# A change to a kernel

A Trainium2 kernel in raw Bass. Each change is traced through the code before it is run; then its result is given, and at the end why.

## The inputs

From the reference program:

~~~python
kernel_name = 'mk_decoder_preln_d2_seqx_r4_00baa5'
~~~

The reference program's inputs, by name, type and shape:

~~~text
x: float32 [2, 1024, 256]
ctx_768: float32 [2, 154, 192]
L0_attn_w_q: float32 [16, 16]
L0_attn_b_q: float32 [16, 16]
L0_attn_phi_q: float32 [16, 16]
L0_attn_w_k: float32 [16, 16]
L0_attn_b_k: float32 [16, 16]
L0_attn_phi_k: float32 [16, 16]
L0_attn_w_v: float32 [16, 16]
L0_attn_b_v: float32 [16, 16]
L0_attn_w_out: float32 [256]
L0_attn_b_out: float32 [256]
L0_xattn_ln1_g: float32 [256]
L0_xattn_ln1_b: float32 [256]
L0_xattn_ln2_g: float32 [192]
L0_xattn_ln2_b: float32 [192]
L0_xattn_Wq: float32 [256, 256]
L0_xattn_bq: float32 [256]
L0_xattn_Wk: float32 [192, 256]
L0_xattn_bk: float32 [256]
L0_xattn_Wv: float32 [192, 256]
L0_xattn_bv: float32 [256]
L0_xattn_Wo: float32 [256, 256]
L0_xattn_bo: float32 [256]
L0_ffn_gate_weight: float32 [8, 256]
L0_ffn_e_score_correction_bias: float32 [8]
L0_ffn_gate_proj: float32 [8, 128, 256]
L0_ffn_up_proj: float32 [8, 128, 256]
L0_ffn_down_proj: float32 [8, 256, 128]
L1_attn_q_w: float32 [256, 256]
L1_attn_q_b: float32 [256]
L1_attn_k_w: float32 [256, 256]
L1_attn_k_b: float32 [256]
L1_attn_v_w: float32 [256, 512]
L1_attn_v_b: float32 [512]
L1_attn_g_w: float32 [256, 512]
L1_attn_g_b: float32 [512]
L1_attn_o_w: float32 [512, 256]
L1_attn_o_b: float32 [256]
L1_xattn_Wq: float32 [256, 512]
L1_xattn_Wk: float32 [192, 512]
L1_xattn_Wv: float32 [192, 512]
L1_xattn_Wo: float32 [512, 256]
L1_xattn_bo: float32 [256]
L1_ffn_k0: bool [512, 1024]
L1_ffn_k1: bool [1024, 1024]
L1_ffn_k2: bool [1024, 256]
L1_ffn_s0: float32 []
L1_ffn_s1: float32 []
L1_ffn_s2: float32 []
~~~

## The kernel

This version passes the check below. Parts that the changes do not touch are left out, as marked.

~~~python
from contextlib import ExitStack
import itertools
import math
import numpy as np
import concourse.bass as bass
from concourse import mybir
from concourse.alu_op_type import AluOpType as ALU
ACT = mybir.ActivationFunctionType
F32 = mybir.dt.float32
F16 = mybir.dt.float16
BF16 = mybir.dt.bfloat16
U8 = mybir.dt.uint8
U32 = mybir.dt.uint32
AX_X = mybir.AxisListType.X
P = 128
B, S, D = 2, 1024, 256
NT = B * S // P
# ... lines 18 to 22 left out
CURVE = STEP * STEP / 2.0
# ... lines 24 to 43 left out
        self.eng, self.sem, self.base, self.seen = eng, sem, 0, 0
# ... lines 45 to 47 left out
    def link(self, ins):
        self.mark(ins)
        self.eng.wait_ge(self.sem, self.base + self.seen)
    def enter(self, i, per):
        self.before = self.base + self.seen
        self.base, self.seen, self.per = self.before + i * per, 0, per
    def leave(self, n):
        assert self.seen == self.per, (self.seen, self.per)
        self.base, self.seen = self.before + n * self.per, 0
def wait(eng, sem, n):
    if not (isinstance(n, int) and n <= 0):
        eng.wait_ge(sem, n)
# ... lines 60 to 77 left out
def table_attention(nc, x, ins, early):
    with ExitStack() as ctx:
        sb = lambda n, s, d=F32: ctx.enter_context(nc.sbuf_tensor(f"t_{n}", s, d))
        signals = ctx.enter_context(Signals(nc))
        sem = lambda n: signals.new(f"t_{n}")
        ps = lambda n, s, d=F32: ctx.enter_context(nc.psum_tensor(f"t_{n}", s, d))
        ident = sb("ident", [P, P])
# ... lines 85 to 107 left out
        quarter, half = sb("quarter", [P, 1]), sb("half", [P, 1])
# ... lines 109 to 129 left out
        GROUPS = QUADS // 2
# ... lines 131 to 186 left out
        def _(g):
# ... lines 188 to 202 left out
            def mask(slot):
                at = 4 * slot % RING
                g.wait_ge(stepped, AT[("exp", exps_for(slot), None)] + 1)
                for c in DIAGONAL[slot % SLOTS]:
                    blk = pT[:, at:at + 4, c:c + P]
                    last = g.affine_select(out=blk, in_=blk, compare_op=ALU.is_ge, fill=0.0, base=0,
                                           pattern=[[0, 4], [1, P]], channel_multiplier=-1)
# ... lines 210 to 217 left out
        def _(v):
# ... lines 219 to 321 left out
            def post_v(n):
                b, heads = n // 2, slice(8 * (n % 2), 8 * (n % 2) + 8)
# ... lines 324 to 346 left out
            def pre_o(n):
                t0, tiles, c0, wide = place_of(n)
# ... lines 349 to 356 left out
            def post_o(n):
                t0, tiles, c0, wide = place_of(n)
# ... lines 359 to 455 left out
        def _(a):
# ... lines 457 to 473 left out
            def exp_step(e):
# ... lines 475 to 480 left out
                a.activation(pT[:, at:at + 3, :].rearrange("p a s -> p (a s)"), sc[s % 2][:], ACT.Exp,
                             scale=CURVE * CURVE / math.sqrt(2 * DH)).then_inc(stepped, 1)
# ... lines 483 to 634 left out
CTX, CK = 154, 192
# ... lines 636 to 639 left out
class Rows:
    RING = 4
    def __init__(self, nc, ctx, signals, name, x, room):
        sb = lambda n, s, d=F32: ctx.enter_context(nc.sbuf_tensor(f"{name}_{n}", s, d))
# ... lines 644 to 652 left out
        self.s_c, self.var_ready, self.rs_ready, self.nm_ready, self.xh_ready, self.xn_ready, self.turned, self.xT_ready = (
            sem(n) for n in ("s_c", "var_ready", "rs_ready", "nm_ready", "xh_ready", "xn_ready", "turned", "xT_ready"))
# ... lines 655 to 717 left out
    def copy(self, a, t, d):
        a.wait_ge(self.turned, t + 1)
        a.copy(self.tile(t), d.rearrange("p (c k) -> p c k", c=4)).then_inc(self.xT_ready, 1)
class Opening:
# ... lines 722 to 728 left out
        self.ident = room[:, 1280:1280 + P]
        self.made, self.var_ready, self.rs_ready, self.nm_ready, self.normed, self.x_turned, self.x_high, self.x_split = (
            sem(n) for n in ("made", "var_ready", "rs_ready", "nm_ready", "normed", "x_turned", "x_high", "x_split"))
    def constants(self, g, own):
        own.link(g.memset(self.sm[:, 5, :], -0.5))
        own.link(g.memset(self.ident, 0.0))
        g.affine_select(out=self.ident, in_=self.ident, compare_op=ALU.not_equal, fill=1.0, base=0,
                        pattern=[[-1, P]], channel_multiplier=1).then_inc(self.made, 1)
# ... lines 737 to 779 left out
        sb = lambda n, s, d=F32: ctx.enter_context(nc.sbuf_tensor(f"ce_{n}", s, d))
        self.room = sb("room", [P, 2 * B * CTX + 8 * D])
        two = lambda n0, n: self.room[:, n0:n0 + 2 * n].rearrange("p (c n) -> p c n", c=2)
# ... lines 783 to 806 left out
class Keys:
# ... lines 808 to 813 left out
        sb = lambda n, s, d=F32: ctx.enter_context(nc.sbuf_tensor(f"ck_{n}", s, d))
# ... lines 815 to 822 left out
    def borrow(self, ahead, cT, psum):
        full = ahead.xT.bitcast(F32)[:]
        two = lambda k: full[:, k].rearrange("p (c n) -> p c n", c=2)
        four = lambda k: full[:, k].rearrange("p (c n) -> p c n", c=4)
        self.wk, self.wv, self.wqT, self.wo = two(0), two(1), four(2), four(3)
        parts = ahead.w16[:].rearrange("p a b n -> p (a b n)")
# ... lines 829 to 833 left out
        self.v16 = [t[:, 0:n].rearrange("p (c n) -> p c n", c=4) for t in (ahead.bhi, ahead.b16)]
        self.bo = ahead.bhi.bitcast(F32)[0:self.LO_ROW + 1, 640:640 + D]
        self.bo16, self.pick = ahead.b16[:, 1280:1280 + D], ahead.b16[:, 1536:1536 + P]
        self.ident = ahead.ident
# ... lines 838 to 850 left out
    def identity(self, g, own):
        own.link(g.memset(self.ident[:], 0.0))
        g.affine_select(out=self.ident[:], in_=self.ident[:], compare_op=ALU.not_equal, fill=1.0, base=0,
                        pattern=[[-1, P]], channel_multiplier=1).then_inc(self.made, 1)
# ... lines 855 to 874 left out
    def high_of(self, a, n):
        src, parts, gain = self.inputs[n]
# ... lines 877 to 880 left out
    def low_of(self, v, n):
        src, parts, gain = self.inputs[n]
# ... lines 883 to 904 left out
    def step_high(self, a, i):
# ... lines 906 to 909 left out
        else:
            ps, parts, gain = self.target(i)
            a.mul(parts[0], ps, gain).then_inc(self.high_set, 1)
    def step_low(self, v, i):
        kind, c = self.STEPS[i]
        if kind != "k":
            ps, parts, gain = self.target(i)
            v.wait_ge(self.high_set, self.split_upto((kind, c)))
            v.scalar_tensor_tensor(parts[1], ps, gain, parts[0], ALU.mult, ALU.subtract).then_inc(self.used, 1)
    def step_product(self, t_, i):
        mm = t_.matmul
# ... lines 921 to 955 left out
def single_attention(nc, x, ins, lent, keys, ahead, early, routes):
# ... lines 957 to 959 left out
    CHUNKS = ((0, P), (P, P), (2 * P, B * CTX - 2 * P))
    LO = Keys.LO_ROW
    THREE = ((0, 0), (0, 1), (1, 0))
    with ExitStack() as ctx:
        sb = lambda n, s, d=F32: ctx.enter_context(nc.sbuf_tensor(f"c0_{n}", s, d))
        signals = ctx.enter_context(Signals(nc))
        sem = lambda n: signals.new(f"c0_{n}")
        ps = lambda n, s, d=F32: ctx.enter_context(nc.psum_tensor(f"c0_{n}", s, d))
# ... lines 968 to 974 left out
        k16, v16 = sb("k16", [P, 2, 2, B * CTX], F16), sb("v16", [P, 2, 2, B * CTX], F16)
# ... lines 976 to 988 left out
        psx, pss, pst, pso, extra = ps("psx", [P, 512]), ps("pss", [P, 2, 512]), ps("pst", [P, 512]), ps("pso", [P, 512]), ps("extra", [P, 512])
        keys.borrow(ahead, early.cT, ps("keys", [P, 2, 512]))
        ident = keys.ident
# ... lines 992 to 1010 left out
        INPUTS = [(t_[0:r, c], p_[0:r, :, c]) for t_, p_ in ((early.wk, wk16), (early.wv, wv16)) for c, r in ((0, P), (1, CK - P))]
        INPUTS += [(early.wqT, wqT16[:]), (early.wo, wo16[:])]
        KV = [(kfull, k16, 0, c) for c in range(2)] + [(vfull, v16, 1, c) for c in range(2)]
# ... lines 1014 to 1016 left out
        def inside(p):
            return 0 <= p < PAIRS
        def two(a):
            return a.rearrange("p (b k) -> p b k", b=B)
        def tokens(k):
            c0, n = CHUNKS[k]
# ... lines 1023 to 1071 left out
        def _(v):
# ... lines 1073 to 1094 left out
            def input_low(n):
                src, parts = INPUTS[n]
# ... lines 1097 to 1102 left out
            def kv_low(n):
                src, parts, _, c = KV[n]
# ... lines 1105 to 1227 left out
        def _(a):
            def input_high(n):
                src, parts = INPUTS[n]
# ... lines 1231 to 1242 left out
            def kv(n):
                dst, parts, j, c = KV[n]
# ... lines 1245 to 1336 left out
        def _(t_):
            mm = t_.matmul
# ... lines 1339 to 1472 left out
def headed_attention(nc, x, ins, keys, signs, rows, opening):
    NH, SLOTS = Keys.NH, Keys.SLOTS
    SCALE = (512 // NH) ** -0.5
    BANKS = ((0, 2, 4), (1, 3, 5), (6, 7))
    ORDER = (6, 1, 0, 3, 2, 7, 4, 5)
    FIRST = (2, 0, 1)
    GROUPS = ((1, 4, 8), (0, 0, 4), (0, 8, 10))
    with ExitStack() as ctx:
        sb = lambda n, s, d=F32: ctx.enter_context(nc.sbuf_tensor(f"c1_{n}", s, d))
        signals = ctx.enter_context(Signals(nc))
        sem = lambda n: signals.new(f"c1_{n}")
        ps = lambda n, s, d=F32: ctx.enter_context(nc.psum_tensor(f"c1_{n}", s, d))
# ... lines 1485 to 1489 left out
        ident = opening.ident
        psx, psq, pss, pst, pso = ps("psx", [P, 512]), ps("psq", [P, 512]), ps("pss", [P, 3, 512]), ps("pst", [P, 2, 512]), ps("pso", [P, 512])
        s_v, s_g = sem("s_v"), sem("s_g")
        q_ready, q_copied, max_ready, exp_done = (sem(n) for n in ("q_ready", "q_copied", "max_ready", "exp_done"))
# ... lines 1494 to 1500 left out
        def inside(t):
            return 0 <= t < NT
# ... lines 1503 to 1531 left out
        def _(v):
# ... lines 1533 to 1556 left out
            def p_low(t, j):
                if inside(t):
                    q = t % 2
                    bank, a, b = GROUPS[j]
# ... lines 1561 to 1602 left out
        def _(a):
# ... lines 1604 to 1627 left out
            def high_p(t, j):
                if inside(t):
                    q = t % 2
                    bank, b0, b1 = GROUPS[j]
# ... lines 1632 to 1653 left out
        def _(t_):
            mm = t_.matmul
# ... lines 1656 to 1669 left out
            def score(t):
                if inside(t):
                    b, q = t // TB, t % 2
                    t_.wait_ge(q_copied, t + 1)
                    for n, h in enumerate(ORDER):
# ... lines 1675 to 1678 left out
                        k, c0 = next((k, CTX * hs.index(h)) for k, hs in enumerate(BANKS) if h in hs)
# ... lines 1680 to 1684 left out
            def turn_p(t, j):
                if inside(t):
                    bank, a, b = GROUPS[j]
# ... lines 1688 to 1721 left out
NE = 8
WSCALE = 64.0
NBLK, BT = 4, 512
class Lent:
    def __init__(self, nc, ctx, signals):
        sb = lambda n, s, d=F32: ctx.enter_context(nc.sbuf_tensor(f"gw_{n}", s, d))
        self.raw = sb("raw", [P, 3, 2048])
        self.parts = [sb(n, [P, 2, 2048], F16) for n in ("gate", "up", "down")]
        self.landed = [signals.new(f"gw_landed{j}") for j in range(3)]
        self.high_done, self.low_done = signals.new("gw_high_done"), signals.new("gw_low_done")
        self.id16 = sb("id16", [P, P], F16)
        self.limit, self.after = sb("limit", [P, NE]), sb("after", [P, NE, NE])
        self.cwT, self.pick = sb("cwT", [P, B * S], F16), sb("pick", [P, NE, P], F16)
        self.made = signals.new("gw_made")
    def constants(self, g, own):
# ... lines 1737 to 1740 left out
        g.affine_select(out=self.id16[:], in_=self.id16[:], compare_op=ALU.not_equal, fill=1.0, base=0,
                        pattern=[[-1, P]], channel_multiplier=1).then_inc(self.made, 1)
        g.iota(self.limit[:], [[-1, NE]], base=2, channel_multiplier=0, allow_small_or_imprecise_dtypes=True).then_inc(self.made, 1)
        g.affine_select(out=self.after[:], in_=self.after[:], compare_op=ALU.is_gt, fill=0.0, base=0,
                        pattern=[[-1, NE], [1, NE]], channel_multiplier=0).then_inc(self.made, 1)
        own.link(g.affine_select(out=self.pick[:], in_=self.pick[:], compare_op=ALU.not_equal, fill=1.0 / WSCALE, base=0,
                                 pattern=[[-1, NE], [0, P]], channel_multiplier=1))
        g.affine_select(out=self.pick[:], in_=self.pick[:], compare_op=ALU.not_equal, fill=1.0 / WSCALE, base=-NE,
                        pattern=[[-1, NE], [0, P]], channel_multiplier=1).then_inc(self.made, 1)
# ... lines 1750 to 1772 left out
        sb = lambda n, s, d=F32: ctx.enter_context(nc.sbuf_tensor(f"mr_{n}", s, d))
# ... lines 1774 to 1835 left out
        two = sc[:].rearrange("p t (g k) -> p t g k", k=2)
# ... lines 1837 to 1850 left out
def experts(nc, x, ins, lent, ahead, routes):
    with ExitStack() as ctx:
        sb = lambda n, s, d=F32: ctx.enter_context(nc.sbuf_tensor(f"m_{n}", s, d))
        signals = ctx.enter_context(Signals(nc))
        sem = lambda n: signals.new(f"m_{n}")
        ps = lambda n, s, d=F32: ctx.enter_context(nc.psum_tensor(f"m_{n}", s, d))
# ... lines 1857 to 1859 left out
        id16, cwT, pick = lent.id16, lent.cwT, lent.pick
# ... lines 1861 to 1894 left out
        def _(v):
            own = Tally(v, s_v)
            L = own.link
            def product(n):
                k = n % 2
                v.wait_ge(silu_done, n + 1)
                v.wait_ge(u_ready, n + 1)
                if n >= 2:
                    v.wait_ge(parts_done, n - 1)
                L(v.tensor_tensor(h[:, k, :], sg[:, k, :], psu[:, k, :], ALU.mult))
                v.tensor_tensor(h[:, k, :], h[:, k, :], psc[:, 0, :], ALU.mult).then_inc(h_ready, 1)
# ... lines 1906 to 1942 left out
        def _(a):
            a.wait_ge(made, 1)
            a.activation(warm[:], warm[:], ACT.Silu)
            def gate(n):
# ... lines 1947 to 1949 left out
                a.activation(sg[:, n % 2, :], psg[:, n % 2, :], ACT.Silu, scale=1.0 / WSCALE).then_inc(silu_done, 1)
            def high(n):
# ... lines 1952 to 1954 left out
                a.copy(hp[:, n % 3, 0, :], h[:, n % 2, :]).then_inc(hi_done, 1)
# ... lines 1956 to 1978 left out
        def _(t_):
            mm = t_.matmul
            t_.wait_ge(lent.made, 5)
            def gate_up(n):
# ... lines 1983 to 1998 left out
                mm(psc[:, 0, :], pick[:, e, :], cwT[:, BT * b:BT * b + BT], start=True, stop=True).then_inc(u_ready, 1)
# ... lines 2000 to 2014 left out
            for n in range(2, NBLK * NE + 2):
# ... lines 2016 to 2032 left out
                if (b, e) == (NBLK - 1, 0):
                    t_.wait_ge(routes.xT_ready, NT)
                ahead.on_tensor(t_, (b, e), turned_ps)
HR, KD, VD = 16, 16, 32
HV = HR * VD
VC = VD + 1
GAIN = 64.0
MID = P // 2
def tables():
    f = np.float32
    half = (f(1.0) / np.power(f(10000.0), np.linspace(0.0, 1.0, KD // 2, dtype=f))).astype(f)
# ... lines 2044 to 2060 left out
class Ahead:
# ... lines 2062 to 2065 left out
        sb = lambda n, s, d=F32: ctx.enter_context(nc.sbuf_tensor(f"ra_{n}", s, d))
# ... lines 2067 to 2071 left out
        self.ident = sb("ident", [P, P])
# ... lines 2073 to 2089 left out
        self.last = room[:, 4096:4096 + 1536]
        self.brow = room[:, 5632:5632 + D]
    def load(self, sp, ins):
        sp.dma_start(self.rawo, ins["L1_attn_o_w"].rearrange("(c p) n -> p c n", p=P)).then_inc(self.s_o, 16)
        n = 0
        for nm, w in (("q", 256), ("k", 256), ("v", 512), ("g", 512)):
            sp.dma_start(self.raw[:, :, n:n + w], ins[f"L1_attn_{nm}_w"].rearrange("(c p) n -> p c n", p=P)).then_inc(self.s_w, 16)
            sp.dma_start(self.last[:, n:n + w], ins[f"L1_attn_{nm}_w"][D - 1:D].broadcast_to((P, w))).then_inc(self.s_last, 16)
            n += w
        for row in (0, self.LO_ROW):
            sp.dma_start(self.brow[row:row + 1], ins["L1_attn_o_b"].unsqueeze(0)).then_inc(self.s_b, 16)
        n = 0
        sp.wait_ge(self.s_w, 4 * 16)
        for nm, w in (("q", 256), ("k", 256), ("v", 512), ("g", 512)):
            sp.dma_start(self.raw[P - 1:P, 1, n:n + w], ins[f"L1_attn_{nm}_b"].unsqueeze(0)).then_inc(self.s_row, 16)
# ... lines 2105 to 2107 left out
    def constants(self, g, own):
# ... lines 2109 to 2113 left out
        g.affine_select(out=self.ident[:], in_=self.ident[:], compare_op=ALU.not_equal, fill=1.0, base=0,
                        pattern=[[-1, P]], channel_multiplier=1).then_inc(self.made, 1)
    def fold(self, g, j):
        c = slice(512 * j, 512 * j + 512)
# ... lines 2118 to 2121 left out
    def power(self, g, n):
        t = slice(*self.SPANS[n])
# ... lines 2124 to 2128 left out
    def spread(self, v, own, n):
        t = slice(*self.SPANS[n])
        sm, L = self.sm, own.link
        me, mo, qe, qo = (self.st[:, t, k] for k in (1, 4, 2, 5))
        v.wait_ge(own.sem, own.base + own.seen)
# ... lines 2134 to 2146 left out
    def turn(self, t_, t, ps):
        t_.wait_ge(self.normed, t + 1)
        wait(t_, self.ready, t)
        for c in range(2):
            last = t_.transpose(ps[:, P * c:P * c + P], self.xn[:, t % 2, P * c:P * c + P], self.ident[:])
        last.then_inc(self.turned, 1)
    def high(self, a, t, ps):
        a.wait_ge(self.turned, t + 1)
        a.copy(self.xT[:, 0:2, P * t:P * t + P], ps[:, 0:2 * P].rearrange("p (c k) -> p c k", c=2)).then_inc(self.high_done, 1)
# ... lines 2156 to 2159 left out
    def weights(self, j):
        c = slice(512 * j, 512 * j + 512)
        return self.raw[:, :, c], self.w16[:, 0, :, c], self.w16[:, 1, :, c]
    def weights_high(self, a, j, n):
# ... lines 2164 to 2168 left out
        a.mul(hi, raw, GAIN).then_inc(self.w_high, 1)
    def weights_low(self, v, j, n):
        raw, hi, lo = self.weights(j)
        v.wait_ge(self.w_high, n)
        v.scalar_tensor_tensor(lo, raw, GAIN, hi, ALU.mult, ALU.subtract).then_inc(self.w_split, 1)
    def on_vector(self, v, own, event, added, ps):
        L = own.link
        heads = lambda a: a.rearrange("p c (h d) -> p c h d", h=HR)
        if event == (0, 3):
            v.wait_ge(self.o_high, 1)
            v.scalar_tensor_tensor(self.wo16[:, 1], self.rawo, GAIN, self.wo16[:, 0], ALU.mult, ALU.subtract).then_inc(self.o_split, 1)
        if event == (0, 7):
# ... lines 2181 to 2183 left out
            L(v.tensor_reduce(mean, heads(self.raw[:, :, 512:1024]), AX_X, ALU.add))
            L(v.tensor_scalar(self.mean[:], self.mean[:], 1.0 / VD, None, ALU.mult))
        if event == (1, 3):
            mean = self.mean[:].rearrange("p (c h) -> p c h", c=2)
            vals = heads(self.raw[:, :, 512:1024])
            v.tensor_tensor(vals, vals, mean.unsqueeze(3).broadcast_to((P, 2, HR, VD)), ALU.subtract).then_inc(self.centred, 1)
# ... lines 2190 to 2192 left out
        if event == (1, 7):
            r = slice(self.LO_ROW, self.LO_ROW + 1)
            v.wait_ge(self.b_high, 2)
            v.scalar_tensor_tensor(self.b16[r, 0:D], self.brow[r], GAIN, self.bhi[r, 0:D], ALU.mult, ALU.subtract).then_inc(self.b_ready, 1)
# ... lines 2197 to 2222 left out
    def on_scalar(self, a, event, ps):
        if event == (0, 2):
            a.wait_ge(self.s_o, 16)
            a.mul(self.wo16[:, 0], self.rawo, GAIN).then_inc(self.o_high, 1)
# ... lines 2227 to 2230 left out
        if event == (1, 5):
            a.wait_ge(self.s_b, 2 * 16)
            a.wait_ge(self.made, 3)
            r = slice(self.LO_ROW, self.LO_ROW + 1)
            a.mul(self.bhi[r, 0:D], self.brow[r], GAIN).then_inc(self.b_high, 1)
            a.mul(self.b16[0:1, 0:D], self.brow[0:1], GAIN).then_inc(self.b_high, 1)
# ... lines 2237 to 2244 left out
def retention(nc, x, ins, ahead, opening):
    with ExitStack() as ctx:
        sb = lambda n, s, d=F32: ctx.enter_context(nc.sbuf_tensor(f"r_{n}", s, d))
        signals = ctx.enter_context(Signals(nc))
        sem = lambda n: signals.new(f"r_{n}")
        ps = lambda n, s, d=F32: ctx.enter_context(nc.psum_tensor(f"r_{n}", s, d))
        psq, psv = ps("psq", [P, 512]), ps("psv", [P, 512])
        ptr = ps("ptr", [P, 512])
        pss = ps("pss", [P, 2, 512])
        pso = ps("pso", [P, 2, 512])
        psd = ps("psd", [P, 512])
        xT, w16, wo16, b16, one16 = ahead.xT, ahead.w16, ahead.wo16, ahead.b16, ahead.one16
# ... lines 2257 to 2270 stand in the diff
        z = sb("z", [P, HV])
# ... lines 2272 to 2281 stand in the diff
            return 0 <= t < NT
        def upto(eng, s, n):
            if n > 0:
                eng.wait_ge(s, min(n, NT))
        STEPS = range(-2, NT + 3)
# ... lines 2287 to 2289 left out
        def _(sp):
            for dst, nm in ((rfloor, "floor"), (keep, "keep")):
                sp.dma_start(dst[:], ins["ret_" + nm]).then_inc(s_norm, 16)
            for some, done in ((slice(1, 3), s_next), (slice(3, TB), s_tab), (slice(0, 1), s_tab)):
                for dst, nm in ((rcos, "cos"), (rsin, "sin")):
                    sp.dma_start(dst[:, some], ins["ret_" + nm][:, some]).then_inc(done, 16)
# ... lines 2296 to 2308 stand in the diff
                if inside(t):
                    g.wait_ge(lo_done, 2 * t + j + 1)
                    for part in range(2):
                        blk = att[:, t % 2, part, 2 * j:2 * j + 2].rearrange("p h g m -> p (h g) m")
# ... lines 2313 to 2327 stand in the diff
                    g.wait_ge(centred, t + 1)
                    g.tensor_tensor(sm[:, q, 2, :], sm[:, q, 1, :], ahead.sm[:, 4, 0:1].broadcast_to((P, HR)), ALU.pow).then_inc(pow_done, 1)
            for s in STEPS:
# ... lines 2331 to 2337 stand in the diff
        def _(v):
            own = Tally(v, s_v)
            L = own.link
            ahead.statistics(v, own, 12, NT)
            ahead.spread(v, own, 2)
            def low(t, j):
                if inside(t):
                    v.wait_ge(hi_done, 2 * t + j + 1)
                    v.tensor_tensor(att[:, t % 2, 1, 2 * j:2 * j + 2].rearrange("p h g m -> p (h g m)"), pss[:].rearrange("p j m -> p (j m)"),
                                    att[:, t % 2, 0, 2 * j:2 * j + 2].rearrange("p h g m -> p (h g m)"), ALU.subtract).then_inc(lo_done, 1)
            def values_low(t):
# ... lines 2349 to 2356 stand in the diff
            def x_center(t):
                if inside(t) and t >= FIRST:
                    ahead.center(v, t)
            def gate(t):
                if inside(t):
                    q = t % 2
                    heads = psv[:].rearrange("p (h d) -> p h d", h=HR)
                    v.wait_ge(silu_done, t + 1)
                    L(v.tensor_tensor(heads, heads, cen[:, q, :, 0:VD], ALU.mult))
                    v.wait_ge(pow_done, t + 1)
                    wait(v, z_turned, t)
                    v.tensor_tensor(z[:].rearrange("p (h d) -> p h d", h=HR), heads,
                                    sm[:, q, 2, :].unsqueeze(2).broadcast_to((P, HR, VD)), ALU.mult).then_inc(z_ready, 1)
            def centre(t):
                if inside(t):
# ... lines 2372 to 2375 left out
                    L(v.scalar_tensor_tensor(low_, cen[:, q, :, VD], EPS, cen[:, q, :, VD], ALU.mult, ALU.mult))
# ... lines 2377 to 2380 left out
                    v.scalar_tensor_tensor(var, var, 1.0 / VD, low_, ALU.mult, ALU.add).then_inc(centred, 1)
            def rotate(t):
                if inside(t):
                    q, c = t % 2, t % TB
                    pair = lambda a: a.rearrange("p (n k) -> p n k", k=2)
                    cos, sin = (ahead.tab0[:, 0], ahead.tab0[:, 1]) if t == 0 else (rcos[:, c, :], rsin[:, c, :])
                    for first, done, n in ((0, ahead.s_tab, 2), (1, s_next, 2), (3, s_tab, 4)):
# ... lines 2388 to 2401 stand in the diff
                    v.wait_ge(s_norm, 2 * 16)
                    new = psd[:, 0:4 * VC].rearrange("p (g d) -> p g d", g=4)
                    if t % TB:
# ... lines 2405 to 2411 stand in the diff
                    v.wait_ge(o_ready, t + 1)
                    v.scalar_tensor_tensor(x[:, t, :], psd[:, 256:512], 1.0 / GAIN, x[:, t, :], ALU.mult, ALU.add).then_inc(x_added, 1)
            def z_low(t):
                if inside(t):
                    q = t % 2
                    v.wait_ge(zhi_done, t + 1)
                    v.tensor_tensor(zT[:, q, 1].rearrange("p c m -> p (c m)"), ptr[:],
                                    zT[:, q, 0].rearrange("p c m -> p (c m)"), ALU.subtract).then_inc(z_split, 1)
            for s in STEPS:
                low(s, 0)
                x_center(s + 5)
# ... lines 2423 to 2433 stand in the diff
                    opening.statistic(v, own, s - 3)
                if s in (7, 13):
                    opening.spread(v, own, (s - 7) // 6)
                if s in (9, 15):
                    opening.offsets(v, (s - 9) // 6)
                if s == NT:
                    opening.low(v, 0, psq)
                    opening.low(v, 1, pss[:, 0])
        @block.scalar
        def _(a):
            def squares(t):
                if inside(t):
                    q = t % 2
                    heads = pso[:, :, 0:8 * VC].rearrange("p a (h d) -> p a h d", d=VC)
                    a.wait_ge(pv_done, t + 1)
                    wait(a, z_ready, t - 1)
                    a.copy(cen[:, q].rearrange("p (a h) d -> p a h d", a=2), heads).then_inc(cen_done, 1)
                    wait(a, sq_used, t)
                    a.activation(sq[:].rearrange("p (a h) d -> p a h d", a=2), heads[:, :, :, 0:VD], ACT.Square).then_inc(sq_done, 1)
            def high(t, j):
                if inside(t):
                    if j == 0:
                        wait(a, pv_done, t - 1)
                    a.wait_ge(scored, 2 * t + j + 1)
                    a.copy(att[:, t % 2, 0, 2 * j:2 * j + 2].rearrange("p h g m -> p (h g m)"), pss[:].rearrange("p j m -> p (j m)")).then_inc(hi_done, 1)
            def copy_turned(t, n, turned, done):
                if inside(t):
# ... lines 2461 to 2467 stand in the diff
                    wait(a, pv_done, t - 1)
# ... lines 2469 to 2475 stand in the diff
                    wait(a, o_ready, t - 1)
                    a.copy(zT[:, t % 2, 0].rearrange("p c m -> p (c m)"), ptr[:]).then_inc(zhi_done, 1)
            def silu(t):
                if inside(t):
                    a.wait_ge(g_psum, t + 1)
                    a.activation(psv[:], psv[:], ACT.Silu, scale=1.0 / GAIN).then_inc(silu_done, 1)
            def x_high(t):
                if inside(t) and t >= FIRST:
                    ahead.high(a, t, psq)
            for s in STEPS:
# ... lines 2486 to 2497 stand in the diff
                if s == NT:
                    opening.high(a, 0, psq)
                    opening.normalise(a, 2)
                    opening.high(a, 1, pss[:, 0])
                    opening.normalise(a, 3)
        @block.tensor
        def _(t_):
            mm = t_.matmul
            t_.wait_ge(ahead.made, 3)
            def score(t, half):
                if inside(t):
                    q = t % 2
                    if half == 0:
                        t_.wait_ge(k_copied, t + 1)
                        wait(t_, lo_done, 2 * t)
                    else:
                        t_.wait_ge(lo_done, 2 * t + 1)
                    for g in range(4):
# ... lines 2516 to 2522 stand in the diff
                    q = t % 2
                    t_.wait_ge(masked, 2 * t + 2)
                    t_.wait_ge(vlo_done, t + 1)
                    if t % TB:
                        t_.wait_ge(u_done, t)
                    wait(t_, sq_done, t)
                    wait(t_, cen_done, t)
# ... lines 2530 to 2537 stand in the diff
                                          start=(t % TB == 0 and g % 2 == 0 and h + pa + pv == 0), stop=(pa == 1), skip_group_check=True)
                    last.then_inc(pv_done, 1)
            def project(t, d, c0, done):
                todo = [(xT[:, 2 * px + c, P * t:P * t + P], w16[:, pw, c, c0:c0 + 512]) for c in range(2) for px, pw in ((0, 0), (0, 1), (1, 0))]
                for i, (l, r) in enumerate(todo):
                    last = mm(d, l, r, start=(i == 0), stop=(i == len(todo) - 1))
                last.then_inc(done, 1)
            def qk(t):
                if inside(t):
# ... lines 2547 to 2562 stand in the diff
                if inside(t):
                    q = t % 2
                    if t == 0:
                        t_.wait_ge(ahead.o_split, 1)
                        t_.wait_ge(ahead.b_ready, 1)
                    t_.wait_ge(z_split, t + 1)
                    wait(t_, x_added, t)
                    todo = [(zT[:, q, pz, c, :], wo16[:, pw, c, :]) for c in range(4) for pz, pw in ((0, 0), (0, 1), (1, 0))]
                    todo += [(one16[:], b16[:, 0:D])]
                    for i, (l, r) in enumerate(todo):
                        last = mm(psd[:, 256:512], l, r, start=(i == 0), stop=(i == len(todo) - 1), skip_group_check=True)
                    last.then_inc(o_ready, 1)
# ... lines 2575 to 2588 stand in the diff
                    t_.wait_ge(z_ready, t + 1)
                    upto(t_, k_copied, t + 4)
                    wait(t_, z_split, t)
                    for c in range(4):
                        last = t_.transpose(ptr[:, P * c:P * c + P], z[:, P * c:P * c + P], ahead.ident[:])
# ... lines 2594 to 2611 stand in the diff
                weigh(s - 1)
                qk(s + 2)
                score(s, 1)
                turn_qk(s + 1, 0, q_turned)
                output(s - 3)
                turn_qk(s + 1, 1, k_turned)
                values(s + 1)
                delta(s)
                turn_z(s - 2)
# ... lines 2621 to 2627 stand in the diff
F1, F2 = 1024, 1024
C1, C2 = F1 // P, F2 // P
NB0 = BT // P
SHRINK = 2.0 ** -5
class Signs:
    def __init__(self, nc, ctx, signals):
        sb = lambda n, s, d=F32: ctx.enter_context(nc.sbuf_tensor(f"fs_{n}", s, d))
# ... lines 2635 to 2638 left out
        self.landed, self.own, self.differed = [sem(f"landed{j}") for j in range(4)], sem("own"), sem("differed")
        self.mix = sb("mix", [P, 3, C1 // 2, F2 // 2], F16)
        self.id16, self.made, self.mixed = sb("id16", [P, P], F16), sem("made"), sem("mixed")
# ... lines 2642 to 2647 left out
    def identity(self, g, own):
        own.link(g.memset(self.id16[:], 0.0))
        g.affine_select(out=self.id16[:], in_=self.id16[:], compare_op=ALU.not_equal, fill=1.0, base=0,
                        pattern=[[-1, P]], channel_multiplier=1).then_inc(self.made, 1)
    def scales(self, v):
        own = Tally(v, self.own)
        L = own.link
# ... lines 2655 to 2678 left out
    def mixture(self, g, n):
# ... lines 2680 to 2684 left out
        to, left, right, op = todo[n]
        g.tensor_tensor(to, left, right, op).then_inc(self.mixed, 1)
    def on_scalar(self, a, s):
        if s in (4, 5):
            a.wait_ge(self.scales_ready, 2)
            a.wait_ge(self.differed, s - 3)
            a.mul(self.w[0][:, s - 4], self.w[0][:, s - 4], self.sign[:, 0:1]).then_inc(self.expanded[0], 1)
        if s in (8, 9):
            c = slice(4 * (s - 8), 4 * (s - 8) + 4)
            a.wait_ge(self.landed[2], 16)
            a.activation(self.w[2][:, c], self.k[2][:, c], ACT.Copy, bias=-1.0, scale=2.0).then_inc(self.expanded[2], 1)
def signed_ffn(nc, x, ins, out, signs, rows, keys, room):
    with ExitStack() as ctx:
        sb = lambda n, s, d=F32: ctx.enter_context(nc.sbuf_tensor(f"f_{n}", s, d))
        signals = ctx.enter_context(Signals(nc))
        sem = lambda n: signals.new(f"f_{n}")
        ps = lambda n, s, d=F32: ctx.enter_context(nc.psum_tensor(f"f_{n}", s, d))
# ... lines 2702 to 2730 left out
        CHUNKS = (0, 4, 1, 5, 2, 6, 3, 7)
# ... lines 2732 to 2737 left out
        def raw_parts(b, i):
            n, bank = CHUNKS[i], tile_bank(b, i)
            if n < HC:
                return bank[:, 0:HT], raw1[:, b % 2, :, n, :]
            return bank[:], raw2[:, b % 2, :, n - HC, :]
        def out_part(u, half, side, part):
            c = HC * half + 2 * (u % UNITS)
            return h2[:, u // UNITS % 2, part, c:c + 2, HT * side:HT * side + HT]
# ... lines 2746 to 2761 left out
        def _(g):
            own = Tally(g, s_g)
            def token_sums(b, i):
                b11, b12, b21, b22 = sources(i)
                g.wait_ge(f_done, 8 * b + 4 * i + 4)
                own.link(g.tensor_tensor(b11, b12, b11, ALU.subtract))
# ... lines 2768 to 2780 left out
        def _(v):
# ... lines 2782 to 2809 left out
            def low(u, half, side, high, split, src):
                v.wait_ge(high, u + 1)
                v.scalar_tensor_tensor(out_part(u, half, side, 1), src, 0.0, out_part(u, half, side, 0), ALU.max, ALU.subtract).then_inc(split, 1)
# ... lines 2813 to 2820 left out
            def add(b, j, bank):
                for t in (TPB * b + j, TPB * b + j + 1):
                    v.wait_ge(summed, TPB * b + j + 2)
                    v.scalar_tensor_tensor(x[:, t, :], bank[:, t % 2, :], signs.sign[:, 5:6], x[:, t, :], ALU.mult, ALU.add).then_inc(added, 1)
# ... lines 2825 to 2885 left out
        def _(a):
# ... lines 2887 to 2895 left out
            def token_high(b, i, j):
# ... lines 2897 to 2902 left out
                a.copy(tm[:, b % 2, 0, i, j], hf[i][j]).then_inc(t_high, 1)
# ... lines 2904 to 2907 left out
            def keep(u, done, into, freed, kept):
                a.wait_ge(done, u + 1)
                wait(a, freed, u - 1)
                a.copy(into[u % 2], halves(z[u % 2])).then_inc(kept, 1)
# ... lines 2912 to 2917 left out
            def high(u, half, side, ready, done, src):
                a.wait_ge(ready, u + 1)
                wait(a, summed, TPB * (u // UNITS - 1))
                a.activation(out_part(u, half, side, 0), src, ACT.Relu).then_inc(done, 1)
# ... lines 2922 to 2979 left out
        def _(t_):
            mm = t_.matmul
            def tile(b, i):
                n, bank = CHUNKS[i], tile_bank(b, i)
# ... lines 2984 to 2997 left out
            def product(u, bank, first, left, right, done):
                into = halves(bank)
                for i in range(2):
                    m = P * (2 * (u % UNITS) + i)
                    for c in range(HC):
                        for part in range(2):
                            last = mm(into[:, i, :], left[:, c, m:m + P], right(u // UNITS % 2, part, c), start=(first and i + c + part == 0),
                                      stop=(c == HC - 1 and part == 1), skip_group_check=True)
                last.then_inc(done, 1)
# ... lines 3007 to 3154 left out
    for to, n in (("gateT", "gate_proj"), ("upT", "up_proj"), ("downT", "down_proj")):
# ... lines 3156 to 3171 left out
~~~

## The check

Each version is built for the chip and then run in the instruction-level simulator with its race detector on. The run must end, and the outputs must be finite and agree with the reference within bounds. A version can fail by a data race, a semaphore race, a deadlock, NaN or inf, wrong values, a read of memory that it has not written, or a refusal by the build. The simulator fills memory that was never written with NaN and refuses most reads of bytes that still belong to an earlier tile. The race detector takes semaphore waits and drains, with what follows from them, as order. Queue order serves between TensorE's matmuls and transposes, except in the row-tile case below; on another engine it does not order a compute instruction's write after an earlier compute instruction's read, whatever the distance. It also counts as data races, when nothing orders them, two engines on one PSUM bank and 32-partition quadrant, reads included; two matmuls from different row tiles of one tiling mode into one bank and quadrant; and two Pool instructions in which different Q7 cores both read or both write the same 16 partitions, the cores being counted from each operand's start partition. A wait on an engine's compute instruction covers its earlier compute instructions. Most reads of SBUF or PSUM bytes last written under another tensor's name are refused, padding included.

## Change 1, to the kernel above

~~~diff
--- before.py
+++ after.py
@@ -2257,14 +2257,15 @@
         ROTS = 3
         rcos, rsin = sb("rcos", [P, TB, 512]), sb("rsin", [P, TB, 512])
         rfloor, keep = sb("rfloor", [P, TB, HR]), sb("keep", [P, 4])
-        rowtile = sb("rowtile", [P, 4])
+        rowtile, id16 = sb("rowtile", [P, 4]), sb("id16", [P, P], F16)
         rb = sb("rb", [P, 512])
-        rot = sb("rot", [P, ROTS, 2, HR, 2 * KD])
-        qkT = sb("qkT", [P, 2, 2, 4, P])
-        v32 = sb("v32", [P, 2, HR, VC])
+        rot = sb("rot", [P, ROTS, 3, HR, 2 * KD], F16)
+        qkT = sb("qkT", [P, 2, 3, 4, P], F16)
         v16 = sb("v16", [P, 2, 2, HR, VC], F16)
         att = sb("att", [P, 2, 2, 4, 4, P], F16)
-        u, us = sb("u", [P, 2, 4, 4, VC]), sb("us", [P, 2, 4, VC])
+        u, us = sb("u", [P, 2, 2, 4, 4, VC], F16), sb("us", [P, 2, 4, VC])
+        us16 = sb("us16", [P, 2, 2, 4, VC], F16)
+        ptr16 = ptr.bitcast(F16)
         cen = sb("cen", [P, 2, HR, VC])
         sq = sb("sq", [P, HR, VD])
         sm = sb("sm", [P, 2, 3, HR])
@@ -2272,10 +2273,10 @@
         zT = sb("zT", [P, 2, 2, 4, P], F16)
         tiny = sb("tiny", [P, 1])
         s_norm, s_next, s_tab, s_v, s_g, s_c = sem("s_norm"), sem("s_next"), sem("s_tab"), sem("s_v"), sem("s_g"), sem("s_c")
-        names = ("qk_ready rot_done q_turned q_copied k_turned k_copied v_psum v_done "
+        names = ("qk_ready rot_done rot_high rot_low swapped us_split q_turned q_copied k_turned k_copied v_psum "
                  "g_psum silu_done scored hi_done lo_done kept_state masked vhi_done vlo_done d_ready u_done pv_done cen_done sq_done sq_used centred pow_done "
                  "z_ready z_turned zhi_done z_split o_ready x_added").split()
-        (qk_ready, rot_done, q_turned, q_copied, k_turned, k_copied, v_psum, v_done,
+        (qk_ready, rot_done, rot_high, rot_low, swapped, us_split, q_turned, q_copied, k_turned, k_copied, v_psum,
          g_psum, silu_done, scored, hi_done, lo_done, kept_state, masked, vhi_done, vlo_done, d_ready, u_done, pv_done, cen_done, sq_done, sq_used, centred, pow_done,
          z_ready, z_turned, zhi_done, z_split, o_ready, x_added) = [sem(n) for n in names]
         def inside(t):
@@ -2296,13 +2297,14 @@
         @block.gpsimd
         def _(g):
             own = Tally(g, s_g)
-            g.memset(rot[:, :, :, :, KD:2 * KD], 0.0).then_inc(s_c, 1)
-            g.memset(v32[:, :, :, VD:VC], 1.0).then_inc(s_c, 1)
-            g.memset(v16[:, :, 0, :, VD:VC], 1.0).then_inc(s_c, 1)
-            g.memset(v16[:, :, 1, :, VD:VC], 0.0).then_inc(s_c, 1)
             own.link(g.memset(rowtile[:], 0.0))
             for h in range(4):
                 own.link(g.memset(rowtile[32 * h:32 * h + 32, h:h + 1], 1.0))
+            own.link(g.memset(id16[:], 0.0))
+            g.affine_select(out=id16[:], in_=id16[:], compare_op=ALU.not_equal, fill=1.0, base=0,
+                            pattern=[[-1, P]], channel_multiplier=1).then_inc(s_c, 1)
+            g.memset(v16[:, :, 0, :, VD:VC], 1.0).then_inc(s_c, 1)
+            g.memset(v16[:, :, 1, :, VD:VC], 0.0).then_inc(s_c, 1)
             ahead.power(g, 2)
             opening.constants(g, own)
             def mask(t, j):
@@ -2313,15 +2315,21 @@
                         last = g.affine_select(out=blk, in_=blk, compare_op=ALU.is_ge, fill=0.0, base=0,
                                                pattern=[[0, 8], [1, P]], channel_multiplier=-1)
                     last.then_inc(masked, 1)
-            def expand(t):
+            def split_state(t):
                 if inside(t) and t % TB != TB - 1:
                     g.wait_ge(kept_state, t + 1)
-                    wait(g, pv_done, t)
-                    g.tensor_tensor(u[:, (t + 1) % 2], us[:, t % 2].unsqueeze(2).broadcast_to((P, 4, 4, VC)),
-                                    rowtile[:].unsqueeze(1).unsqueeze(3).broadcast_to((P, 4, 4, VC)), ALU.mult).then_inc(u_done, 1)
+                    wait(g, u_done, t)
+                    own.link(g.tensor_copy(us16[:, t % 2, 0], us[:, t % 2]))
+                    g.tensor_tensor(us16[:, t % 2, 1], us[:, t % 2], us16[:, t % 2, 0], ALU.subtract).then_inc(us_split, 1)
                 elif inside(t):
                     g.wait_ge(kept_state, t + 1)
-                    g.tensor_copy(tiny[:], us[:, t % 2, 0, 0:1]).then_inc(u_done, 1)
+                    g.tensor_copy(tiny[:], us[:, t % 2, 0, 0:1]).then_inc(us_split, 1)
+            def swap(t):
+                if inside(t):
+                    keys, swap_ = rot[:, t % ROTS, 1], rot[:, t % ROTS, 2]
+                    g.wait_ge(rot_low, t + 1)
+                    g.tensor_copy(swap_[:, :, 0:KD], keys[:, :, KD:2 * KD])
+                    g.tensor_copy(swap_[:, :, KD:2 * KD], keys[:, :, 0:KD]).then_inc(swapped, 1)
             def power(t):
                 if inside(t):
                     q = t % 2
@@ -2331,7 +2339,8 @@
                 mask(s, 0)
                 mask(s, 1)
                 power(s - 1)
-                expand(s)
+                swap(s + 2)
+                split_state(s)
                 if s in (8, 14):
                     opening.power(g, (s - 8) // 6)
         @block.vector
@@ -2349,8 +2358,8 @@
                 if inside(t):
                     q = t % 2
                     v.wait_ge(vhi_done, t + 1)
-                    v.wait_ge(v_done, t + 1)
-                    v.tensor_tensor(v16[:, q, 1, :, 0:VD], v32[:, q, :, 0:VD], v16[:, q, 0, :, 0:VD], ALU.subtract).then_inc(vlo_done, 1)
+                    v.scalar_tensor_tensor(v16[:, q, 1, :, 0:VD], psv[:].rearrange("p (h d) -> p h d", h=HR), 1.0 / GAIN,
+                                           v16[:, q, 0, :, 0:VD], ALU.mult, ALU.subtract).then_inc(vlo_done, 1)
             def x_low(t):
                 if inside(t) and t >= FIRST:
                     ahead.low(v, t, psq)
@@ -2388,14 +2397,17 @@
                         if t == first:
                             v.wait_ge(done, n * 16)
                     v.wait_ge(qk_ready, t + 1)
-                    wait(v, rot_done, t)
+                    wait(v, rot_low, t)
                     own.mark(v.tensor_tensor(pair(rb[:])[:, :, 0], pair(psq[:])[:, :, 1], pair(sin)[:, :, 0], ALU.mult))
                     L(v.tensor_tensor(pair(rb[:])[:, :, 1], pair(psq[:])[:, :, 0], pair(sin)[:, :, 1], ALU.mult))
                     L(v.tensor_tensor(psq[:], psq[:], cos, ALU.mult))
-                    wait(v, k_turned, t - ROTS + 1)
-                    wait(v, d_ready, t - ROTS + 1)
-                    heads = lambda a: a.rearrange("p (a h d) -> p a h d", a=2, h=HR)
-                    v.tensor_tensor(rot[:, t % ROTS, :, :, 0:KD], heads(psq[:]), heads(rb[:]), ALU.add).then_inc(rot_done, 1)
+                    v.tensor_tensor(psq[:], psq[:], rb[:], ALU.add).then_inc(rot_done, 1)
+            def rotated_low(t):
+                if inside(t):
+                    parts = rot[:, t % ROTS, 0:2]
+                    v.wait_ge(rot_high, t + 1)
+                    v.tensor_tensor(parts[:, :, :, KD:2 * KD], psq[:].rearrange("p (a h d) -> p a h d", a=2, h=HR),
+                                    parts[:, :, :, 0:KD], ALU.subtract).then_inc(rot_low, 1)
             def state(t):
                 if inside(t):
                     v.wait_ge(d_ready, t + 1)
@@ -2405,7 +2417,7 @@
                         v.wait_ge(kept_state, t)
                         L(v.tensor_tensor(us[:, t % 2], us[:, (t + 1) % 2], new, ALU.add))
                         new = us[:, t % 2]
-                    wait(v, u_done, t - 1)
+                    wait(v, us_split, t - 1)
                     v.tensor_tensor(us[:, t % 2], new, keep[:].unsqueeze(2).broadcast_to((P, 4, VC)), ALU.mult).then_inc(kept_state, 1)
             def add(t):
                 if inside(t):
@@ -2423,11 +2435,12 @@
                 gate(s - 2)
                 rotate(s + 2)
                 low(s, 1)
+                rotated_low(s + 2)
                 centre(s - 1)
+                values_low(s + 1)
                 state(s)
                 add(s - 3)
                 z_low(s - 2)
-                values_low(s + 1)
                 x_low(s + 4)
                 if 0 <= s - 3 < opening.SPANS[1][1]:
                     v.wait_ge(x_added, s - 2)
@@ -2461,7 +2474,23 @@
                     a.wait_ge(turned, t + 1)
                     if n == 0:
                         wait(a, pv_done, t - 1)
-                    a.copy(qkT[:, t % 2, n].rearrange("p g m -> p (g m)"), ptr[:]).then_inc(done, 1)
+                    which, wide = (slice(0, 1), 512) if n == 0 else (slice(1, 3), 1024)
+                    a.copy(qkT[:, t % 2, which].rearrange("p a g m -> p (a g m)"), ptr16[:, 0:wide]).then_inc(done, 1)
+            def rotated_high(t):
+                if inside(t):
+                    wait(a, k_turned, t - ROTS + 1)
+                    wait(a, d_ready, t - ROTS + 1)
+                    a.wait_ge(rot_done, t + 1)
+                    a.copy(rot[:, t % ROTS, 0:2, :, 0:KD], psq[:].rearrange("p (a h d) -> p a h d", a=2, h=HR)).then_inc(rot_high, 1)
+            def expand(t):
+                if inside(t):
+                    a.wait_ge(us_split, t + 1)
+                    wait(a, pv_done, t)
+                    if t == 0:
+                        a.wait_ge(s_c, 3)
+                    for h in range(4):
+                        last = a.activation(u[:, (t + 1) % 2, :, :, h, :], us16[:, t % 2], ACT.Copy, scale=rowtile[:, h:h + 1])
+                    last.then_inc(u_done, 1)
             def values(t):
                 if inside(t):
                     a.wait_ge(v_psum, t + 1)
@@ -2469,7 +2498,6 @@
                     wait(a, d_ready, t - 1)
                     heads = psv[:].rearrange("p (h d) -> p h d", h=HR)
                     a.mul(v16[:, t % 2, 0, :, 0:VD], heads, 1.0 / GAIN).then_inc(vhi_done, 1)
-                    a.mul(v32[:, t % 2, :, 0:VD], heads, 1.0 / GAIN).then_inc(v_done, 1)
             def z_high(t):
                 if inside(t):
                     a.wait_ge(z_turned, t + 1)
@@ -2486,12 +2514,14 @@
                 high(s, 0)
                 squares(s - 1)
                 high(s, 1)
+                rotated_high(s + 2)
                 copy_turned(s + 1, 0, q_turned, q_copied)
                 copy_turned(s + 1, 1, k_turned, k_copied)
                 values(s + 1)
                 z_high(s - 2)
                 x_high(s + 4)
                 silu(s - 1)
+                expand(s)
                 if s == 15:
                     opening.normalise(a, 0)
                     opening.normalise(a, 1)
@@ -2516,7 +2546,11 @@
                         for j in range(2):
                             h = 2 * half + j
                             r = slice(32 * h, 32 * h + 32)
-                            last = mm(pss[:, j, P * g:P * g + P], qkT[r, q, 1, g, :], qkT[r, q, 0, g, :], start=(g == 0), stop=True, skip_group_check=True)
+                            mm(pss[:, j, P * g:P * g + P], qkT[r, q, 1, g, :], qkT[r, q, 0, g, :], start=(g == 0), stop=False, skip_group_check=True)
+                        for j in range(2):
+                            h = 2 * half + j
+                            r = slice(32 * h, 32 * h + 32)
+                            last = mm(pss[:, j, P * g:P * g + P], qkT[r, q, 2, g, :], qkT[r, q, 0, g, :], start=False, stop=True, skip_group_check=True)
                     last.then_inc(scored, 1)
             def weigh(t):
                 if inside(t):
@@ -2530,8 +2564,9 @@
                     for g in range(4):
                         bank, c0 = g // 2, 4 * VC * (g % 2)
                         if t % TB:
-                            mm(pso[:, bank, c0:c0 + 4 * VC], qkT[:, q, 0, g, :], u[:, q, g].rearrange("p h d -> p (h d)"),
-                               start=(g % 2 == 0), stop=False, skip_group_check=True)
+                            for part in range(2):
+                                mm(pso[:, bank, c0:c0 + 4 * VC], qkT[:, q, 0, g, :], u[:, q, part, g].rearrange("p h d -> p (h d)"),
+                                   start=(g % 2 == 0 and part == 0), stop=False, skip_group_check=True)
                         for h in range(4):
                             for pa, pv in ((0, 0), (0, 1), (1, 0)):
                                 last = mm(pso[:, bank, c0 + VC * h:c0 + VC * h + VC], att[:, q, pa, h, g, :], v16[:, q, pv, 4 * g + h, :],
@@ -2547,16 +2582,16 @@
                     if t == 0:
                         t_.wait_ge(ahead.w_split, 3)
                     upto(t_, ahead.ready, t + (2 if t + 1 >= FIRST else 1))
-                    wait(t_, rot_done, t)
+                    wait(t_, rot_low, t)
                     project(t, psq[:], 0, qk_ready)
             def values(t):
                 if inside(t):
                     wait(t_, z_ready, t - 2)
-                    wait(t_, v_done, t)
+                    wait(t_, vlo_done, t)
                     project(t, psv[:], 512, v_psum)
             def gates(t):
                 if inside(t):
-                    upto(t_, v_done, t + 3)
+                    upto(t_, vlo_done, t + 3)
                     wait(t_, z_ready, t)
                     project(t, psv[:], 1024, g_psum)
             def output(t):
@@ -2575,14 +2610,17 @@
             def turn_qk(t, n, done):
                 if inside(t):
                     if n == 0:
-                        t_.wait_ge(s_c, 4)
-                        t_.wait_ge(rot_done, t + 1)
+                        t_.wait_ge(s_c, 3)
+                        t_.wait_ge(rot_low, t + 1)
                         upto(t_, z_split, t - 3)
                         wait(t_, k_copied, t)
                     else:
                         t_.wait_ge(q_copied, t + 1)
-                    for g in range(4):
-                        last = t_.transpose(ptr[:, P * g:P * g + P], rot[:, t % ROTS, n, 4 * g:4 * g + 4, :].rearrange("p h d -> p (h d)"), ahead.ident[:])
+                        t_.wait_ge(swapped, t + 1)
+                    for which in (0,) if n == 0 else (1, 2):
+                        for g in range(4):
+                            to = P * (4 * (which // 2) + g)
+                            last = t_.transpose(ptr16[:, to:to + P], rot[:, t % ROTS, which, 4 * g:4 * g + 4, :].rearrange("p h d -> p (h d)"), id16[:])
                     last.then_inc(done, 1)
             def turn_z(t):
                 if inside(t):
@@ -2594,18 +2632,19 @@
                     last.then_inc(z_turned, 1)
             def turn_x(t):
                 if inside(t) and t >= FIRST:
-                    t_.wait_ge(rot_done, t - 1)
+                    t_.wait_ge(rot_low, t - 1)
                     ahead.turn(t_, t, psq)
             def delta(t):
                 if inside(t):
                     q = t % 2
-                    t_.wait_ge(v_done, t + 1)
-                    t_.wait_ge(rot_done, t + 1)
+                    t_.wait_ge(vlo_done, t + 1)
+                    t_.wait_ge(swapped, t + 1)
                     wait(t_, kept_state, t)
                     for g in range(4):
-                        for h in range(4):
-                            last = mm(psd[32 * h:32 * h + 32, VC * g:VC * g + VC], rot[:, t % ROTS, 1, 4 * g + h, :], v32[:, q, 4 * g + h, :],
-                                      start=(g == 0), stop=True, skip_group_check=True)
+                        for which, part in itertools.product((1, 2), range(2)):
+                            for h in range(4):
+                                last = mm(psd[32 * h:32 * h + 32, VC * g:VC * g + VC], rot[:, t % ROTS, which, 4 * g + h, :], v16[:, q, part, 4 * g + h, :],
+                                          start=(g == 0 and which == 1 and part == 0), stop=(which == 2 and part == 1), skip_group_check=True)
                     last.then_inc(d_ready, 1)
             for s in STEPS:
                 score(s, 0)
@@ -2621,7 +2660,7 @@
                 turn_x(s + 4)
                 gates(s - 1)
                 if s == NT:
-                    t_.wait_ge(rot_done, NT)
+                    t_.wait_ge(rot_low, NT)
                     t_.wait_ge(lo_done, 2 * NT)
                     opening.turn(t_, 0, psq)
                     opening.turn(t_, 1, pss[:, 0])
~~~

### Trace

1. The hunks in order.
   - Allocations: adds `id16` and `us16`; `rot`, `qkT` and `u` become F16 with changed axes; `v32` goes; `ptr16` is a bitcast of bank `ptr`.
   - Names: `rot_high`, `rot_low`, `swapped` and `us_split` come, `v_done` goes.
   - Pool: `s_c` now counts 3. `split_state` and `swap` are added, `expand` leaves.
   - Vector: `values_low` reads `psv`, `rotate` ends in `psq`, `rotated_low` is new, `state` waits on `us_split`, and `values_low` moves earlier.
   - Scalar: wider turned copy, `rotated_high`, `expand`; the `v32` copy goes.
   - Tensor: score, weigh and delta get split products, turns are F16, waits are renamed.

2. Space. `rot` goes from 12288 to 9216 bytes, `qkT` from 8192 to 6144, and `v32` frees 4224. `u` stays at 4224, `us16` adds 1056 and `id16` adds 256. The sum shrinks.

3. Algebra. `rot` plane 0 is q as [hi|lo], plane 1 is k as [hi|lo], plane 2 is k as [lo|hi]. Score sums planes 1 and 2 against 0, which gives hi·hi+lo·lo+hi·lo+lo·hi, the whole product. In delta, rows 0-15 get k_hi·v plus k_lo·v and rows 16-31 get the same two terms. The q hi and lo rows then meet the full state. The ones column of `v16` is 1 in part 0 and 0 in part 1, so it stays exact.

4. Are the new bytes written before they are read? `rotated_high` fills columns 0:KD of planes 0 and 1, `rotated_low` fills KD:2KD, and `swap` fills both halves of plane 2. `s_c` has three increments: `id16`, then the two `v16` memsets. The rowtile memsets precede them. Scalar waits for 3 before the first `expand`, and tensor waits for 3 before the first turn. All are covered.

5. Slot reuse of `rot`, t=3. `rotated_high(3)` waits `k_turned` 1 and `d_ready` 1, so turn and delta of t=0 are done. Does Pool still read plane 1 of t=0? The turn waited `swapped` 1, which closes it. `rotated_low(3)` follows `rot_high` 4, and `swap(3)` follows `rot_low` 4, so both inherit the order. The two copies in `swap` write disjoint halves, and neither reads what the other writes.

6. Bank `psq`. The last add of `rotate(t)` increments `rot_done`, scalar reads after `rot_done` t+1, and vector reads after `rot_high` t+1. Tensor's `qk(t)` waits `rot_low` t. `turn_x(s+4)` waits `rot_low` s+3, meaning `rotated_low(s+2)`, the newest user. The `opening.turn` at s=16 waits `rot_low` 16. `rb` is rewritten only after `rot_low` t, later on vector than the add that read it. No two engines meet in the bank.

7. Bank `psv`. `values_low` waits `vhi_done`, so scalar's read is over. `gates(s-1)` waits `vlo_done` min(s+2,16), so the read of t=s+1 is over before the overwrite. `values(t)` waits `vlo_done` t and `z_ready` t-2. For `v16`, scalar waits `pv_done` t-1 and `d_ready` t-1 before writing the slot of t-2. The low part follows through `vhi_done`, so delta's new reads of both parts are covered.

8. Bank `ptr`. The q turn writes halves 0:512, copied with `wide` 512. Plane 1 goes to 0:512 and plane 2 to 512:1024, copied with 1024 into planes 1:3. Each transpose covers 128 F16 columns from an even start. The PSUM page of the Trainium skill has such elements land at their own addresses when pairs are aligned words. The k turn waits `q_copied`, and `turn_z(s-2)` waits `k_copied` s+2. Input, identity and output are all F16.

9. Written bits. Score, bank j: g=0 starts, later groups find clear columns, and the second product adds. Within a half each bank sees one row tile, h=2·half+j; the `lo_done` waits separate the halves. Delta: each h starts once in its own quadrant at g=0, first product, and later g find cleared columns. Weigh starts only with part 0 and even g. `psd` columns 256:512 are completed in one group, so a later start there loses nothing.

10. State slots. `split_state(t)` waits `u_done` t, so `expand(t-1)` and hence `expand(t-2)`, the last reader of the `us16` slot, is complete. The hi copy is linked before the subtraction. `expand(t)` waits `us_split` t+1 and `pv_done` t, so `weigh(t-1)` has finished with the `u` slot. At t=7, `split_state` only copies `tiny`; `expand(7)` reads `us16[:,1]` left by t=5, finite and unused since weigh skips u at t=8. The same holds at t=15 with t=13.

11. In `state`, the first write of `us[:, t % 2]` stands before `wait(v, us_split, t - 1)`. Can Pool still read it for t-2? `d_ready` t+1 follows tensor's `weigh(t-1)`, which waited `masked` 2t. Those masks follow `split_state(t-2)` on Pool, and a wait on an engine's compute instruction covers its earlier compute instructions. For t=9 this includes the tiny read of t=7. Ordered.

12. Deadlock, middle trip s=5. `qk(7)` needs `rot_low` 7 from s=4. Vector `rotate(7)` then needs `qk(7)`. Scalar `high(5,1)` needs `score(5,1)`, later than `qk(7)`, and `rotated_high(7)` then proceeds. `turn_qk(6,1)` needs `swapped` 7, which Pool gave in s=4. `values(6)` follows, then scalar, then `values_low(6)`. Does its move ahead of `state(5)` and `z_low(3)` block tensor? `output(2)` before it needs `z_split` 3 and `x_added` 2, both from s=4. `delta(5)` needs `vlo_done` 6 and `kept_state` 5, from s=4. `expand(5)`, last on scalar, waits on `state(5)` through Pool, and nothing before them in s=5 needs it. At s=-2 only qk, rotate, rotated parts and swap of t=0 run. At the end every count reaches 16 at most.

13. Operands. `u[:, slot, :, :, h, :]` is [P,2,4,33], as is `us16[:, t % 2]`. The scale is a [P,1] fp32 pointer; the ScalarE page allows per-partition scale pointers, though the builder's handling for Copy is not printed. Pool touches only SBUF. `values_low` has one PSUM input. The removed names have no printed users left.

14. Range. `rot` and the state now pass through F16. The table scaling is in left-out lines, so overflow cannot be shown; hi plus lo keeps about 22 bits for ordinary magnitudes.

15. Weighing: no fault emerges. The riskiest new access is Pool's read of `rot` plane 1 across slot reuse, closed by `t_.wait_ge(swapped, t + 1)` before `k_turned`. The remaining doubt is F16 range and the Copy scale pointer. The forecast is a pass.

Verdict before the run: it passes the check (chance of passing: 80 in 100).

### Result

The version passed the check. It also gave the right result on a Trainium2 chip.

## Why change 1 passed

A near version failed with a data race:

~~~text
RaceCondition: Serialization hazard (Pool instruction with Q7 core 0 writing SBUF partitions 32-47 then Pool instruction with Q7 core 2 writing SBUF partitions 32-47): the earlier instruction is Pool instruction #157 and engine Pool is only synchronized with Pool instructions through #155 when the current instruction issues; two Q7 cores both reading, or both writing, the same 16 SBUF partitions at the same time can corrupt data and hang the Pool engine (seen on trn2 hardware). Make the Pool engine wait for the earlier instruction's completion before it issues the current one.
Earlier instruction:
[cut]
~~~

From that version to this one:

~~~diff
--- before.py
+++ after.py
@@ -2298,4 +2298,7 @@
         def _(g):
             own = Tally(g, s_g)
+            own.link(g.memset(rowtile[:], 0.0))
+            for h in range(4):
+                own.link(g.memset(rowtile[32 * h:32 * h + 32, h:h + 1], 1.0))
             own.link(g.memset(id16[:], 0.0))
             g.affine_select(out=id16[:], in_=id16[:], compare_op=ALU.not_equal, fill=1.0, base=0,
@@ -2303,8 +2306,4 @@
             g.memset(v16[:, :, 0, :, VD:VC], 1.0).then_inc(s_c, 1)
             g.memset(v16[:, :, 1, :, VD:VC], 0.0).then_inc(s_c, 1)
-            own.link(g.memset(rowtile[:], 0.0))
-            for h in range(4):
-                last = g.memset(rowtile[32 * h:32 * h + 32, h:h + 1], 1.0)
-            last.then_inc(s_c, 1)
             ahead.power(g, 2)
             opening.constants(g, own)
@@ -2489,5 +2488,5 @@
                     wait(a, pv_done, t)
                     if t == 0:
-                        a.wait_ge(s_c, 4)
+                        a.wait_ge(s_c, 3)
                     for h in range(4):
                         last = a.activation(u[:, (t + 1) % 2, :, :, h, :], us16[:, t % 2], ACT.Copy, scale=rowtile[:, h:h + 1])
@@ -2612,5 +2611,5 @@
                 if inside(t):
                     if n == 0:
-                        t_.wait_ge(s_c, 4)
+                        t_.wait_ge(s_c, 3)
                         t_.wait_ge(rot_low, t + 1)
                         upto(t_, z_split, t - 3)
~~~

The easiest place to break is the Pool setup. `g.memset(rowtile[32 * h:32 * h + 32, h:h + 1], 1.0)` starts at partition 32, 64 or 96 for h of 1 to 3, and the Q7 cores are counted from that start. At h=1 core 0 writes partitions 32-47. In a Pool instruction starting at 0, core 2 serves them.

The passing version wraps each `rowtile` memset in `own.link`, whose `wait_ge` holds Pool until it completes. It does this before `own.link(g.memset(id16[:], 0.0))`, which starts at 0. The kernel before the change linked the same lines.

Of its `rowtile` memsets the near version linked only the full one, then issued the four with no wait between or after them and went on to `ahead.power(g, 2)`. Its message names core 0 writing 32-47 in #157, then core 2 writing 32-47, with Pool synchronized through #155. That fits the linked memset as #155 and h=1 as #157. The later instruction is likely in `ahead.power`, whose body is left out, since the message is cut before naming it.

The rule on two cores and one 16-partition group is the message's, which reports it seen on trn2. The GPSIMD page adds that consecutive Pool instructions are no barrier between cores.

The two `v16` memsets need no link between them: they write disjoint parts of `v16`, and both start at partition 0, so each core keeps its own partitions.

The trace in hindsight. The forecast was right, but the trace never tested the Pool core hazard. Step 4 saw that "The rowtile memsets precede them" and checked only that the bytes are written before they are read; the waits inside `own.link` went unexamined. Steps 5 to 12 closed the data paths and the waits.

Step 12 is false in "every count reaches 16 at most": `scored`, `hi_done`, `lo_done` and `masked` gain two per tile and reach 32, as `t_.wait_ge(lo_done, 2 * NT)` shows.

The pass settles the Copy scale pointer doubt of step 13, and the F16 range doubt of step 14 for the tested inputs. Step 14 rested on left-out table scaling.

To carry over. When Pool setup instructions are added, moved or unlinked, list each operand's start partition, count the Q7 cores from it, and require a completion wait or an explicit drain between any two, adjacent or not, in which different cores read, or different cores write, the same 16 partitions.
